# A change to a kernel

A Trainium2 kernel in raw Bass. Each change is traced through the code before it is run; then its result is given, and at the end why.

## The inputs

From the reference program:

~~~python
kernel_name = 'mk_gnn_ffn_d1_gnn_r8_933d51'
~~~

The reference program's inputs, by name, type and shape:

~~~text
x: float32 [1250, 512]
src: int32 [20000]
dst: int32 [20000]
L0_gnn_W_self: float32 [512, 512]
L0_gnn_W_neigh: float32 [512, 512]
L0_gnn_b: float32 [512]
L0_ffn_w_gate: float32 [1408, 512]
L0_ffn_w_up: float32 [1408, 512]
L0_ffn_w_down: float32 [512, 1408]
~~~

## The kernel

This version passes the check below. Parts that the changes do not touch are left out, as marked.

~~~python
from contextlib import ExitStack
import concourse.bass as bass
from concourse import mybir
F32 = mybir.dt.float32
F32R = mybir.dt.float32r
BF16 = mybir.dt.bfloat16
U16 = mybir.dt.uint16
I32 = mybir.dt.int32
ALU = mybir.AluOpType
ACT = mybir.ActivationFunctionType
P = 128
WIN = 48
ROUND = 12582912.0
LN_EPS = 1e-5
NORM_EPS = 1e-12
Q_EPS = 1e-5
SLOPE = 0.01
def gnn_ffn(nc, x, src, dst, w_self, w_neigh, bias, w_gate, w_up, w_down, out):
    N, D = x.shape
    E = src.shape[0]
    F = w_gate.shape[0]
    TP = 125
    NT = N // TP
    KD = D // P
    NF = F // P
    NC = -(-E // P)
    NCP = 160
    EPD = E // N
    STEP = P // EPD
    LEAD = (WIN - STEP) // 2
    NB = -(-N // WIN)
    assert (N, D, E, F) == (TP * NT, 512, EPD * N, 1408) and NC == 157 and WIN % STEP == 0
    HOT = 4
    RW = 4 * P
    RAWS = 4
    CH = [(0, 418), (418, 416), (834, 416)]
    CW = 424
# ... lines 38 to 47 left out
    used = {"small": 0}
    def place(name, shape, dt, region, offset=0):
        return nc.alloc_sbuf_tensor_at(name, shape, dt, offset=at[region] + offset)
    def small(name, shape, dt):
        width = {F32: 4, F32R: 4, I32: 4, BF16: 2, U16: 2}[dt]
        for n in shape[1:]:
            width *= n
        o = used["small"]
        used["small"] = o + -(-width // 32) * 32
        assert used["small"] <= 12288
        return place(name, shape, dt, "small", o)
    x_sb = place("x_sb", [TP, NT, D], F32, "x")
    tq_gu = place("tq_gu", [P, 2 * NF, D], BF16, "tq_gu")
    tq_d = place("tq_d", [P, KD, F], BF16, "tq_d")
    xnT = place("xnT", [P, NT, D], F32, "xz")
    z = place("z", [TP, NT, D], F32, "xz")
    raw = place("raw", [P, RAWS, RW], F32, "raw")
    w_sb = place("w_sb", [P, KD, 2 * D], F32, "w")
    hot_dst = place("hot_dst", [P, HOT, NT * WIN], BF16, "hot")
    hot_src = place("hot_src", [P, HOT, P], BF16, "hot", HOT * NT * WIN * 2)
    y_hi = place("y_hi", [TP, NT, D], F32R, "y")
    y_lo = place("y_lo", [TP, NT, D], F32R, "y", NT * D * 4)
    a_t = place("a_t", [TP, NT, N], F32R, "a")
# ... lines 71 to 79 left out
    HS = 4
# ... lines 81 to 91 left out
    ident_b = small("ident_b", [P, P], BF16)
    ones = small("ones", [P, P], F32)
    ones_r = small("ones_r", [P, 2], F32R)
    zeros = small("zeros", [P, P], BF16)
    eps = small("eps", [P, 1], F32)
    iota = small("iota", [P, 512], U16)
    win0 = small("win0", [P, NCP], F32)
    dst_f = small("dst_f", [P, NCP], F32)
    src_hi = small("src_hi", [P, NCP], F32)
    src_lo = small("src_lo", [P, NCP], F32)
    key = small("key", [P, NCP], F32)
    tmp = small("tmp", [P, NCP], F32)
# ... lines 104 to 106 left out
    bias_b = small("bias_b", [P, D], F32)
    absum = small("absum", [P, 132], F32)
    nscale = small("nscale", [P, 132], F32)
    th_hi = small("th_hi", [P, 132], F32)
    th_lo = small("th_lo", [P, 132], F32)
# ... lines 112 to 115 left out
    rdeg = small("rdeg", [P, NT], F32)
    ss = small("ss", [P, NT], F32)
# ... lines 118 to 120 left out
    sd1 = small("sd1", [P, NT], F32)
    rs1 = small("rs1", [P, NT], F32)
    hot_gen = place("hot_gen", [P, NT * 50], BF16, "hot")
    deg_sum = small("deg_sum", [P, NT], F32)
    blk0 = small("blk0", [P, 25], F32)
    xn = place("xn", [TP, 2, D], F32, "xn")
    junk = place("junk", [TP, D], F32, "raw")
    with ExitStack() as ctx:
        bank = [ctx.enter_context(nc.psum_tensor(f"bank{i}", [P, 512], F32)) for i in range(8)]
        def bf(i):
            return bank[i][:, :].bitcast(BF16)
        def sem(name):
            return ctx.enter_context(nc.semaphore(name))
        const_done = sem("const_done")
        edges_in = sem("edges_in")
        x_in = [sem(f"x_in{t}") for t in range(NT)]
        w_in = sem("w_in")
        raw_in = [sem(f"raw_in{i}") for i in range(RAWS)]
        out_done = sem("out_done")
        prep = sem("prep")
# ... lines 141 to 149 left out
        z_ready = sem("z_ready")
        yhi_done = sem("yhi_done")
        ylo_done = sem("ylo_done")
        z_done = sem("z_done")
        hot_made = sem("hot_made")
        hot_used = sem("hot_used")
        block_done = sem("block_done")
        block_out = sem("block_out")
        abs_done = sem("abs_done")
        scales = sem("scales")
        above = sem("above")
        ternary = sem("ternary")
        SLOTS = 8 * NT
        FIRST = 6
        def chunks_in(slot):
            def upto(s):
                return 0 if s < FIRST else min(NC, -(-NC * (s - FIRST + 1) // (SLOTS - FIRST)))
            return range(upto(slot - 1), upto(slot))
        def window(c):
            k, off = divmod(STEP * c - LEAD, WIN)
            parts = [(k, off, 0, WIN - off), (k + 1, 0, WIN - off, off)]
            return [p for p in parts if 0 <= p[0] < NB and p[3]]
        first_chunk = [min(c for c in range(NC) if any(p[0] == k for p in window(c))) for k in range(NB)]
        last_chunk = [max(c for c in range(NC) if any(p[0] == k for p in window(c))) for k in range(NB)]
        def blocks_ending(slot):
            return [k for k in range(NB) if last_chunk[k] in chunks_in(slot)]
        loads = []
# ... lines 177 to 183 left out
        job_load = [(l, i) for l, (_, n) in enumerate(loads) for i in range(n)]
        JOBS = len(job_load)
        load_end = [sum(n for _, n in loads[:l + 1]) for l in range(len(loads))]
        assert JOBS == 3 * NF * KD
        def tq_of(j):
            if j < 2 * NF * KD:
                return tq_gu[:, j // KD, (j % KD) * P:(j % KD + 1) * P]
            o, f = divmod(j - 2 * NF * KD, NF)
            return tq_d[:, o, f * P:(f + 1) * P]
        def raw_of(j):
            l, i = job_load[j]
            return raw[:, l % RAWS, i * P:(i + 1) * P]
        def jobs_in(slot, lag):
            def upto(s):
                return max(0, min(JOBS, -(-JOBS * (s - lag + 1) // (SLOTS - 6))))
            return range(upto(slot - 1), upto(slot))
        LN_GROUPS = [(0, 1), (1, 4), (4, NT)]
        GB, GC = 50, 32
        GK, GQ = N // GB, NCP // GC
# ... lines 203 to 205 left out
        gen_out = sem("gen_out")
        gen_sum = sem("gen_sum")
        gen_taken = sem("gen_taken")
        deg_ready = sem("deg_ready")
        rdeg_done = sem("rdeg_done")
        n_ready = sem("n_ready")
        hsum = sem("hsum")
        leaky = sem("leaky")
        squares = sem("squares")
# ... lines 215 to 225 left out
        UNITS = [(f, c) for f in range(NF) for c in range(len(CH))]
        NU = len(UNITS)
        LAG = 3
        TURN = ["G0", "U0", "D1", "G1", "U1", "D2", "G2", "U2", "D3", "G3", "U3", "D0"]
        BY_ACT = {"G0", "U0", "D1", "D2", "D3"}
# ... lines 231 to 237 left out
        RING = 7
# ... lines 239 to 253 left out
        def adds_to(u, o):
            return 3 * (u - 3) + o
        def took_sem(what):
            return act_took if what in BY_ACT else dve_took
        def bank_of(u, what):
            return bank[index[u, what] % RING]
        def general_dve(dve):
            any_outside = dve.value_load(flag[0:1, 0:1])
            with dve.If(any_outside):
                dve.wait_ge(block_out, NB)
                dve.wait_ge(hot_used, NC - 1)
                dve.sem_inc(gen_out, 1)
                dve.sem_inc(gen_taken, 1)
                for sweep in range(2):
                    with dve.Fori(0, GQ) as q:
                        with dve.Fori(0, GK) as k:
                            cs = bass.ds(q * GC, GC)
                            dve.drain()
                            dve.wait_ge(gen_sum, 1 + (sweep * GQ + q) * NT)
                            nc.vector.tensor_scalar(tmp[:, 0:GC], dst_f[:, cs], blk0[:, bass.ds(k, 1)], None, ALU.subtract)
                            dve.drain()
                            nc.vector.tensor_scalar(win0[:, 0:GC], tmp[:, 0:GC], 0.0, None, ALU.is_ge)
                            dve.drain()
                            nc.vector.scalar_tensor_tensor(out=win0[:, 0:GC], in0=tmp[:, 0:GC], scalar=float(GB - 1),
                                                           in1=win0[:, 0:GC], op0=ALU.is_le, op1=ALU.mult)
                            nc.vector.scalar_tensor_tensor(out=key[:, 0:GC], in0=src_hi[:, cs], scalar=float(GB),
                                                           in1=tmp[:, 0:GC], op0=ALU.mult, op1=ALU.add)
                            dve.drain()
                            nc.vector.scalar_tensor_tensor(out=tmp[:, 0:GC], in0=key[:, 0:GC], scalar=1.0, in1=win0[:, 0:GC],
                                                           op0=ALU.add, op1=ALU.mult)
                            dve.drain()
                            nc.vector.tensor_scalar(key[:, 0:GC], tmp[:, 0:GC], 1.0, None, ALU.subtract)
                            dve.drain()
                            nc.vector.tensor_copy(tmp[:, 0:GC], src_lo[:, cs])
                            dve.drain()
                            done = ((sweep * GQ + q) * GK + k) * GC
                            for j in range(GC):
                                dve.wait_ge(gen_used, 1 + done + j)
                                nc.vector.tensor_scalar(hot_src[:, 0, 0:TP], iota[:, 0:TP], tmp[:, j:j + 1], None, ALU.is_equal)
                                nc.vector.tensor_scalar(hot_gen[:, 0:NT * GB], iota[:, 0:NT * GB], key[:, j:j + 1], None,
                                                        ALU.is_equal).then_inc(gen_hot, 1)
                            dve.wait_ge(gen_used, 1 + done + GC)
                            for s in range(NT):
                                last = nc.vector.tensor_scalar(a_t[:, s, bass.ds(k * GB, GB)], bank[7][0:TP, s * GB:(s + 1) * GB],
                                                               1.0, None, ALU.mult)
                            last.then_inc(gen_out, 1)
                        for t in range(NT):
                            dve.wait_ge(gen_sum, 1 + (sweep * GQ + q) * NT + t + 1)
                            if sweep == 0:
                                nc.vector.tensor_copy(tmp[0:TP, 0:1], bank[6][0:TP, 0:1])
                                dve.drain()
                                nc.vector.tensor_tensor(deg_sum[0:TP, t:t + 1], deg_sum[0:TP, t:t + 1], tmp[0:TP, 0:1],
                                                        ALU.add).then_inc(gen_taken, 1)
                            else:
                                nc.vector.scalar_tensor_tensor(out=z[:, t, :], in0=bank[6][0:TP, :], scalar=deg_sum[0:TP, t:t + 1],
                                                               in1=z[:, t, :], op0=ALU.mult, op1=ALU.add).then_inc(gen_taken, 1)
                    if sweep == 0:
                        dve.drain()
                        nc.vector.tensor_scalar(rdeg[0:TP, :], deg_sum[0:TP, :], 1.0, None, ALU.max)
                        dve.drain()
                        nc.vector.reciprocal(deg_sum[0:TP, :], rdeg[0:TP, :])
                        dve.drain()
        def general_pe(pe):
            any_outside = pe.value_load(flag[0:1, 0:1])
            with pe.If(any_outside):
                pe.wait_ge(z_done, NT)
                pe.wait_ge(ylo_done, NT)
                pe.sem_inc(gen_used, 1)
                pe.sem_inc(gen_sum, 1)
                for sweep in range(2):
                    with pe.Fori(0, GQ) as q:
                        with pe.Fori(0, GK) as k:
                            done = ((sweep * GQ + q) * GK + k) * GC
                            pe.wait_ge(gen_out, 1 + (sweep * GQ + q) * GK + k)
                            for j in range(GC):
                                pe.wait_ge(gen_hot, done + j + 1)
                                nc.tensor.matmul(bank[7][0:TP, 0:NT * GB], hot_src[:, 0, 0:TP], hot_gen[:, 0:NT * GB],
                                                 start=j == 0, stop=j == GC - 1).then_inc(gen_used, 1)
                        pe.wait_ge(gen_out, 1 + (sweep * GQ + q + 1) * GK)
                        for t in range(NT):
                            pe.wait_ge(gen_taken, 1 + (sweep * GQ + q) * NT + t)
                            if sweep == 0:
                                for s in range(NT):
                                    last = nc.tensor.matmul(bank[6][0:TP, 0:2], a_t[:, s, t * TP:(t + 1) * TP], ones_r[0:TP, :],
                                                            start=s == 0, stop=s == NT - 1)
                            else:
                                for s in range(NT):
                                    for y in (y_hi, y_lo):
                                        last = nc.tensor.matmul(bank[6][0:TP, :], a_t[:, s, t * TP:(t + 1) * TP], y[:, s, :],
                                                                start=s == 0 and y is y_hi, stop=s == NT - 1 and y is y_lo)
                            last.then_inc(gen_sum, 1)
        block = ctx.enter_context(nc.Block())
        @block.sync
        def _(sp):
            sp.wait_ge(const_done, 1)
            for i, v in enumerate((src, dst)):
                sp.dma_start(e_i[:, 2 * i, :], v[0:P * P].rearrange("(c e) -> c e", e=P)).then_inc(edges_in, 16)
                n = E // P - P
                sp.dma_start(e_i[0:n, 2 * i + 1, :], v[P * P:(P + n) * P].rearrange("(c e) -> c e", e=P)).then_inc(edges_in, 16)
                sp.dma_start(e_i[n:n + 1, 2 * i + 1, 0:E - (P + n) * P],
                             v[(P + n) * P:E].rearrange("(c e) -> c e", c=1)).then_inc(edges_in, 16)
            for t in range(NT):
                sp.dma_start(x_sb[0:112, t, :], x[t * TP:t * TP + 112, :]).then_inc(x_in[t], 16)
                sp.dma_start(x_sb[112:TP, t, :], x[t * TP + 112:(t + 1) * TP, :]).then_inc(x_in[t], 16)
                if t == 0:
                    sp.dma_start(w_sb[:, :, 0:D], w_neigh.rearrange("(k p) n -> p k n", p=P)).then_inc(w_in, 16)
                    sp.dma_start(w_sb[:, :, D:2 * D], w_self.rearrange("(k p) n -> p k n", p=P)).then_inc(w_in, 16)
                    sp.dma_start(bias_b[:, :], bias.rearrange("(a n) -> a n", a=1).to_broadcast([P, D])).then_inc(w_in, 16)
            for l, (w, n) in enumerate(loads):
                if l >= RAWS:
                    sp.wait_ge(ternary, load_end[l - RAWS])
                sp.dma_start(raw[:, l % RAWS, 0:n * P], w).then_inc(raw_in[l % RAWS], 16)
            for t in range(NT):
                sp.wait_ge(o_done, t + 1)
                sp.dma_start(out[t * TP:t * TP + 112, :], o_sb[0:112, t, :]).then_inc(out_done, 16)
                sp.dma_start(out[t * TP + 112:(t + 1) * TP, :], o_sb[112:TP, t, :]).then_inc(out_done, 16)
            sp.wait_ge(out_done, 32 * NT)
        @block.gpsimd
        def _(pool):
            nc.gpsimd.memset(e_i[:], -1).then_inc(const_done, 1)
            nc.gpsimd.memset(ident[:], 1.0).then_inc(const_done, 1)
            nc.gpsimd.memset(ident_b[:], 1.0).then_inc(const_done, 1)
            pool.wait_ge(const_done, 3)
            for m in (ident, ident_b):
                nc.gpsimd.affine_select(out=m[:], in_=m[:], compare_op=ALU.is_equal, fill=0.0, base=0,
                                        pattern=[[-1, P]], channel_multiplier=1).then_inc(const_done, 1)
            nc.gpsimd.iota(win0[:], pattern=[[STEP, NCP]], base=-LEAD, channel_multiplier=0,
                           allow_small_or_imprecise_dtypes=True).then_inc(const_done, 1)
            nc.gpsimd.iota(iota[:], pattern=[[1, 512]], base=0, channel_multiplier=0,
                           allow_small_or_imprecise_dtypes=True).then_inc(const_done, 1)
            nc.gpsimd.iota(blk0[:], pattern=[[GB, GK]], base=0, channel_multiplier=0,
                           allow_small_or_imprecise_dtypes=True).then_inc(const_done, 1)
            nc.gpsimd.memset(ones[:], 1.0).then_inc(const_done, 1)
            nc.gpsimd.memset(zeros[:], 0.0).then_inc(const_done, 1)
            nc.gpsimd.memset(eps[:], LN_EPS).then_inc(const_done, 1)
            nc.gpsimd.memset(deg_sum[:], 0.0).then_inc(const_done, 1)
            step = 0
            for l, (_, n) in enumerate(loads):
                js = slice(load_end[l] - n, load_end[l])
                pool.wait_ge(abs_done, load_end[l])
                nc.gpsimd.tensor_scalar(nscale[:, js], absum[:, js], -1.0 / P, -Q_EPS, ALU.mult, ALU.add).then_inc(scales, 1)
                step += 1
                pool.wait_ge(scales, step)
                nc.gpsimd.tensor_scalar(th_hi[:, js], nscale[:, js], -0.5, 0.0, ALU.mult, ALU.add).then_inc(scales, 1)
                nc.gpsimd.tensor_scalar(th_lo[:, js], nscale[:, js], 0.5, 0.0, ALU.mult, ALU.add).then_inc(scales, 1)
                step += 2
                pool.wait_ge(scales, step)
                for j in range(js.start, js.stop):
                    nc.gpsimd.tensor_scalar(tq_of(j), raw_of(j), th_hi[:, j:j + 1], None, ALU.is_gt).then_inc(above, 1)
            for n in range(NU + LAG):
                if 1 <= n <= NU:
                    u = n - 1
                    w = CH[UNITS[u][1]][1]
                    pool.wait_ge(silu_done, u + 1)
                    pool.wait_ge(dve_took, took[u, "U3"])
                    if u >= 2:
                        pool.wait_ge(hlo_done, u - 1)
                    nc.gpsimd.tensor_tensor(hh[:, u % 2, 0:w], sg[:, u % 2, 0:w], u_acc[:, u % 2, 0:w], ALU.mult).then_inc(h_done, 1)
                if n >= LAG + 3:
                    u = n - LAG
                    s0, w = CH[UNITS[u][1]]
                    for o in range(1, KD):
                        pool.wait_ge(act_took, took[u, f"D{o}"])
                        if u >= 6:
                            pool.wait_ge(d_added, adds_to(u - 3, o))
                        to = acc[:, o, s0:s0 + w]
                        nc.gpsimd.tensor_tensor(to, to, d_one[:, o - 1, u % 2, 0:w], ALU.add).then_inc(d_added, 1)
        @block.scalar
        def _(act):
            def layernorm_root(g, ready, var, sdev, done):
                a, b = g
                act.wait_ge(ready, b)
                nc.scalar.activation(sdev[0:TP, a:b], var[0:TP, a:b, 1], ACT.Sqrt, bias=eps[0:TP, :]).then_inc(done, 1)
            act.wait_ge(const_done, 12)
            for slot in range(SLOTS + 8):
                t, i = divmod(slot, 8)
                if slot == 0:
                    layernorm_root(LN_GROUPS[0], stats, mv, sd, root)
                    act.wait_ge(xn_T, 1)
                    nc.scalar.activation(xnT[:, 0, 0:KD * TP], bank[3][:, 0:KD * TP], ACT.Copy).then_inc(xnT_done, 1)
                    layernorm_root(LN_GROUPS[1], stats, mv, sd, root)
                if slot == 4:
                    layernorm_root(LN_GROUPS[2], stats, mv, sd, root)
                if i == 1 and 1 <= t <= NT:
                    act.wait_ge(y_ready, t)
                    nc.scalar.activation(y_hi[:, t - 1, :], bank[4 + (t - 1) % 2][0:TP, :], ACT.Copy).then_inc(yhi_done, 1)
                if i == 5 and t + 1 < NT:
                    act.wait_ge(xn_T, t + 2)
                    nc.scalar.activation(xnT[:, t + 1, 0:KD * TP], bank[3][:, 0:KD * TP], ACT.Copy).then_inc(xnT_done, 1)
                if slot < SLOTS:
                    for j in jobs_in(slot, 0):
                        l, _ = job_load[j]
                        act.wait_ge(raw_in[l % RAWS], 16 * (l // RAWS + 1))
                        nc.scalar.activation(tq_of(j), raw_of(j), ACT.Abs, accum_out=absum[:, j:j + 1]).then_inc(abs_done, 1)
                    for k in blocks_ending(slot):
                        act.wait_ge(block_done, k + 1)
                        n = min(WIN, N - k * WIN)
                        nc.scalar.activation(
                            a_t[:, :, k * WIN:k * WIN + n],
                            bank[k % 3][0:TP, 0:NT * WIN].rearrange("p (s d) -> p s d", d=WIN)[:, :, 0:n],
                            ACT.Copy).then_inc(block_out, 1)
            for n in range(NT + 4):
                if n < NT:
                    act.wait_ge(leaky, n + 1)
                    if n >= 1:
                        act.wait_ge(squares, n)
                    nc.scalar.activation(junk[:], z[:, n, :], ACT.Square, accum_out=ss[0:TP, n:n + 1]).then_inc(squares, 1)
                    act.wait_ge(squares, n + 1)
                    nc.scalar.activation(nrm[0:TP, n:n + 1], ss[0:TP, n:n + 1], ACT.Sqrt).then_inc(norms, 1)
                if 1 <= n <= NT:
                    act.wait_ge(stats1, n)
                    nc.scalar.activation(sd1[0:TP, n - 1:n], mv1[0:TP, n - 1:n, 1], ACT.Sqrt, bias=eps[0:TP, :]).then_inc(root1, 1)
                if 3 <= n < NT + 3:
                    t = n - 3
                    act.wait_ge(x1n_T, t + 1)
                    nc.scalar.activation(x1nT[:, :, t * TP:(t + 1) * TP],
                                         bank[4 + t % 2][:, 0:KD * TP].rearrange("p (k s) -> p k s", k=KD),
                                         ACT.Copy).then_inc(x1nT_done, 1)
            def ternary_out(f, down):
                act.wait_ge(t_ready, 2 * f + 1 + down)
                if not down:
                    if f >= 2:
                        act.wait_ge(piece_ready, index[3 * (f - 2) + 2, "U3"] + 1)
                    nc.scalar.activation(t_gu[:, f % 2, :, :].rearrange("p a d -> p (a d)"), bf(7)[:, 0:2 * D],
                                         ACT.Copy).then_inc(t_done, 1)
                else:
                    if f >= 2:
                        act.wait_ge(piece_ready, index[3 * (f - 2) + 2, "D0"] + 1)
                    nc.scalar.activation(t_d[:, f % 2, :], bf(7)[:, 0:D], ACT.Copy).then_inc(t_done, 1)
# ... lines 483 to 488 left out
            def take(u, what, to):
                f, c = UNITS[u]
                n = CH[c][1]
                k = int(what[1])
                j = {"G": 4 * f + k, "U": 4 * NF + 4 * f + k, "D": 8 * NF + NF * k + f}[what[0]]
                act.wait_ge(piece_ready, index[u, what] + 1)
                nc.scalar.activation(to, bank_of(u, what)[:, 0:n], ACT.Copy, scale=nscale[:, j:j + 1]).then_inc(act_took, 1)
# ... lines 496 to 533 left out
        def _(dve):
            steps = [0]
            def link(ins):
                steps[0] += 1
                ins.then_inc(prep, 1)
                dve.wait_ge(prep, steps[0])
            def normalize(t):
                if t >= 2:
                    dve.wait_ge(xn_T, t - 1)
                nc.vector.tensor_scalar(xn[:, t % 2, :], x_sb[:, t, :], mv[0:TP, t, 0:1], rs[0:TP, t:t + 1],
                                        ALU.subtract, ALU.mult).then_inc(normed, 1)
            def statistics(g):
                for t in range(*g):
                    dve.wait_ge(x_in[t], 32)
                    nc.vector.bn_stats(bn[0:TP, t, :], x_sb[:, t, :]).then_inc(bn_done, 1)
                for t in range(*g):
                    dve.wait_ge(bn_done, t + 1)
                    nc.vector.bn_aggr(mv[0:TP, t, :], bn[0:TP, t, :]).then_inc(stats, 1)
            def reciprocals(i):
                a, b = LN_GROUPS[i]
                dve.wait_ge(root, i + 1)
                nc.vector.reciprocal(rs[0:TP, a:b], sd[0:TP, a:b]).then_inc(rstd, 1)
                dve.wait_ge(rstd, i + 1)
            dve.wait_ge(const_done, 12)
            nc.vector.tensor_copy(ones_r[:], ones[:, 0:2]).then_inc(prep, 1)
            steps[0] += 1
            dve.wait_ge(edges_in, 96)
# ... lines 561 to 565 left out
            srcs, dsts = bank[5][:, 0:NCP], bank[5][:, NCP:2 * NCP]
            nc.vector.tensor_copy(dst_f[:], dsts).then_inc(prep, 1)
            steps[0] += 1
            link(nc.vector.tensor_scalar(tmp[:], srcs, (TP - 1) / 2, 1.0 / TP, ALU.subtract, ALU.mult))
# ... lines 570 to 585 left out
            for slot in range(SLOTS + 8):
# ... lines 587 to 593 left out
                if i == 2 and 1 <= t <= NT:
                    dve.wait_ge(yhi_done, t)
                    nc.vector.tensor_tensor(y_lo[:, t - 1, :], bank[4 + (t - 1) % 2][0:TP, :],
                                            y_hi[:, t - 1, :].bitcast(F32), ALU.subtract).then_inc(ylo_done, 1)
                if i == 3 and 1 <= t <= NT:
                    dve.wait_ge(z_ready, t)
                    if t == 1:
                        dve.wait_ge(w_in, 48)
                    nc.vector.tensor_tensor(z[:, t - 1, :], bank[6 + (t - 1) % 2][0:TP, :], bias_b[0:TP, :],
                                            ALU.add).then_inc(z_done, 1)
                if slot < SLOTS:
                    for c in chunks_in(slot):
                        if c >= HOT:
                            dve.wait_ge(hot_used, c - HOT + 1)
                        nc.vector.tensor_scalar(hot_src[:, c % HOT, 0:TP], iota[:, 0:TP], src_lo[:, c:c + 1], None, ALU.is_equal)
                        nc.vector.tensor_scalar(hot_dst[:, c % HOT, :], iota[:, 0:NT * WIN], key[:, c:c + 1], None,
                                                ALU.is_equal).then_inc(hot_made, 1)
                for j in jobs_in(slot, 4):
                    dve.wait_ge(above, j + 1)
                    nc.vector.scalar_tensor_tensor(out=tq_of(j), in0=raw_of(j), scalar=th_lo[:, j:j + 1], in1=tq_of(j),
                                                   op0=ALU.is_lt, op1=ALU.subtract).then_inc(ternary, 1)
            general_dve(dve)
            dve.wait_ge(deg_ready, 1)
            nc.vector.tensor_scalar(rdeg[0:TP, :], bank[2][0:TP, 0:2 * NT].rearrange("p (t a) -> p t a", a=2)[:, :, 0],
                                    1.0, None, ALU.max).then_inc(rdeg_done, 1)
            dve.wait_ge(rdeg_done, 1)
            nc.vector.reciprocal(rs[0:TP, :], rdeg[0:TP, :]).then_inc(rdeg_done, 1)
            dve.wait_ge(rdeg_done, 2)
            nc.vector.tensor_scalar(rdeg[0:TP, :], rs[0:TP, :], good[0:TP, :], None, ALU.mult).then_inc(rdeg_done, 1)
            dve.wait_ge(rdeg_done, 3)
            for n in range(NT + 2):
                if n < NT:
                    dve.wait_ge(n_ready, n + 1)
                    nc.vector.scalar_tensor_tensor(out=z[:, n, :], in0=bank[n % 2][0:TP, :], scalar=rdeg[0:TP, n:n + 1],
                                                   in1=z[:, n, :], op0=ALU.mult, op1=ALU.add).then_inc(hsum, 1)
                if 1 <= n <= NT:
                    t = n - 1
                    dve.wait_ge(norms, t + 1)
                    nc.vector.tensor_scalar(nrm[0:TP, t:t + 1], nrm[0:TP, t:t + 1], NORM_EPS, None, ALU.max).then_inc(inv_done, 1)
                    dve.wait_ge(inv_done, 2 * t + 1)
                    nc.vector.reciprocal(inv[0:TP, t:t + 1], nrm[0:TP, t:t + 1]).then_inc(inv_done, 1)
                    if n < NT:
                        dve.wait_ge(hsum, n + 1)
                        nc.vector.scalar_tensor_tensor(out=z[:, n, :], in0=z[:, n, :], scalar=SLOPE, in1=z[:, n, :],
                                                       op0=ALU.mult, op1=ALU.max).then_inc(leaky, 1)
                    dve.wait_ge(inv_done, 2 * t + 2)
                    nc.vector.scalar_tensor_tensor(out=x_sb[:, t, :], in0=z[:, t, :], scalar=inv[0:TP, t:t + 1],
# ... lines 641 to 701 left out
        def _(pe):
            def transpose_xn(t, ready, to, done):
                pe.wait_ge(ready, t + 1)
                for k in range(KD):
                    last = nc.tensor.transpose(to[:, k * TP:(k + 1) * TP], xn[:, t % 2, k * P:(k + 1) * P], ident[0:TP, 0:TP])
                last.then_inc(done, 1)
            def add_chunk(c):
                pe.wait_ge(hot_made, c + 1)
                parts = window(c)
                for k, d0, w0, n in parts:
                    if c == first_chunk[k] and k >= 3:
                        pe.wait_ge(block_out, k - 2)
                    last = nc.tensor.matmul(
                        bank[k % 3][0:TP, 0:NT * WIN].rearrange("p (s d) -> p s d", d=WIN)[:, :, d0:d0 + n],
                        hot_src[:, c % HOT, 0:TP],
                        hot_dst[:, c % HOT, :].rearrange("p (s d) -> p s d", d=WIN)[:, :, w0:w0 + n],
                        start=c == first_chunk[k], stop=c == last_chunk[k], skip_group_check=True)
                    if c == last_chunk[k]:
                        last.then_inc(block_done, 1)
                    elif (k, d0, w0, n) == parts[-1]:
                        last.then_inc(hot_used, 1)
            pe.wait_ge(const_done, 12)
            pe.wait_ge(prep, 2)
            for i, (rows, col) in enumerate(((P, 0), (32, P), (P, NCP), (32, NCP + P))):
                last = nc.tensor.transpose(bank[5][:, col:col + rows], e_f[0:rows, i, :], ident[0:rows, 0:rows])
            last.then_inc(edges_T, 1)
            transpose_xn(0, normed, bank[3], xn_T)
            for slot in range(SLOTS):
                t, i = divmod(slot, 8)
                if i == 0:
                    pe.wait_ge(xnT_done, t + 1)
                    if t == 0:
                        pe.wait_ge(w_in, 48)
                    if t >= 2:
                        pe.wait_ge(ylo_done, t - 1)
                if i == 4 and t >= 2:
                    pe.wait_ge(z_done, t - 1)
                if slot == 4:
                    pe.wait_ge(prep, 9)
                    nc.tensor.matmul(bank[6][:, 0:1], ones[:], inside[:], start=True, stop=True).then_inc(edges_T, 1)
                    pe.wait_ge(prep, 14)
                k, half = i % 4, i // 4
                to = bank[(6 if half else 4) + t % 2]
                last = nc.tensor.matmul(to[0:TP, :], xnT[:, t, k * TP:(k + 1) * TP], w_sb[:, k, half * D:(half + 1) * D],
                                        start=k == 0, stop=k == KD - 1)
                if k == KD - 1:
                    last.then_inc(z_ready if half else y_ready, 1)
                if i == 4 and t + 1 < NT:
                    transpose_xn(t + 1, normed, bank[3], xn_T)
                for c in chunks_in(slot):
                    add_chunk(c)
            general_pe(pe)
            pe.wait_ge(block_out, NB)
            pe.wait_ge(prep, 1)
            for t in range(NT):
                for s in range(NT):
                    last = nc.tensor.matmul(bank[2][0:TP, 2 * t:2 * t + 2], a_t[:, s, t * TP:(t + 1) * TP], ones_r[0:TP, :],
                                            start=s == 0, stop=s == NT - 1, skip_group_check=True)
            last.then_inc(deg_ready, 1)
            pe.wait_ge(ylo_done, NT)
            for n in range(NT + 3):
                if n < NT:
                    if n >= 2:
                        pe.wait_ge(hsum, n - 1)
                    for s in range(NT):
                        for y in (y_hi, y_lo):
                            last = nc.tensor.matmul(bank[n % 2][0:TP, :], a_t[:, s, n * TP:(n + 1) * TP], y[:, s, :],
                                                    start=s == 0 and y is y_hi, stop=s == NT - 1 and y is y_lo)
                    last.then_inc(n_ready, 1)
                if 3 <= n:
                    t = n - 3
                    if t >= 2:
                        pe.wait_ge(x1nT_done, t - 1)
                    if t == 0:
                        pe.wait_ge(z_done, NT)
                    transpose_xn(t, normed1, bank[4 + t % 2], x1n_T)
            def ternary_in(f, down):
                pe.wait_ge(ternary, JOBS)
                if 2 * f + down:
                    pe.wait_ge(t_done, 2 * f + down)
                if not down:
                    for a in range(2):
                        for k in range(KD):
                            last = nc.tensor.transpose(bf(7)[:, a * D + k * P:a * D + (k + 1) * P],
                                                       tq_gu[:, a * NF + f, k * P:(k + 1) * P], ident_b[:])
                else:
                    for o in range(KD):
                        last = nc.tensor.transpose(bf(7)[:, o * P:(o + 1) * P], tq_d[:, o, f * P:(f + 1) * P], ident_b[:])
                last.then_inc(t_ready, 1)
            ternary_in(0, 0)
            ternary_in(0, 1)
# ... lines 793 to 835 left out
_INS = ["x", "src", "dst", "L0_gnn_W_self", "L0_gnn_W_neigh", "L0_gnn_b", "L0_ffn_w_gate", "L0_ffn_w_up", "L0_ffn_w_down"]
def kernel(**inputs):
# ... lines 838 to 842 left out
    for name in _INS:
        a = np.ascontiguousarray(inputs[name])
        arrays[f"in_{name}"] = a
        args.append(nc.dram_tensor(f"in_{name}", a.shape, mybir.dt.from_np(a.dtype), kind="ExternalInput").ap())
    shape = arrays["in_x"].shape
    args.append(nc.dram_tensor("out_x", shape, F32, kind="ExternalOutput").ap())
# ... lines 849 to 852 left out
~~~

## The check

Each version is built for the chip and then run in the instruction-level simulator with its race detector on. The run must end, and the outputs must be finite and agree with the reference within bounds. A version can fail by a data race, a semaphore race, a deadlock, NaN or inf, wrong values, a read of memory that it has not written, or a refusal by the build. The simulator fills memory that was never written with NaN and refuses most reads of bytes that still belong to an earlier tile.

## Change 1, to the kernel above

~~~diff
--- before.py
+++ after.py
@@ -54,7 +54,7 @@
             width *= n
         o = used["small"]
         used["small"] = o + -(-width // 32) * 32
-        assert used["small"] <= 12288
+        assert used["small"] <= 12288, 0
         return place(name, shape, dt, "small", o)
     x_sb = place("x_sb", [TP, NT, D], F32, "x")
     tq_gu = place("tq_gu", [P, 2 * NF, D], BF16, "tq_gu")
@@ -64,7 +64,10 @@
     raw = place("raw", [P, RAWS, RW], F32, "raw")
     w_sb = place("w_sb", [P, KD, 2 * D], F32, "w")
     hot_dst = place("hot_dst", [P, HOT, NT * WIN], BF16, "hot")
-    hot_src = place("hot_src", [P, HOT, P], BF16, "hot", HOT * NT * WIN * 2)
+    SB, SBS = 8, 3
+    hot_src = place("hot_src", [P, SBS, SB, P], BF16, "tq_d")
+    deg_row = place("deg_row", [2, N], F32, "w")
+    below = place("below", [P, 4 * P], BF16, "hot", HOT * NT * WIN * 2)
     y_hi = place("y_hi", [TP, NT, D], F32R, "y")
     y_lo = place("y_lo", [TP, NT, D], F32R, "y", NT * D * 4)
     a_t = place("a_t", [TP, NT, N], F32R, "a")
@@ -92,7 +95,6 @@
     ident_b = small("ident_b", [P, P], BF16)
     ones = small("ones", [P, P], F32)
     ones_r = small("ones_r", [P, 2], F32R)
-    zeros = small("zeros", [P, P], BF16)
     eps = small("eps", [P, 1], F32)
     iota = small("iota", [P, 512], U16)
     win0 = small("win0", [P, NCP], F32)
@@ -121,10 +123,10 @@
     sd1 = small("sd1", [P, NT], F32)
     rs1 = small("rs1", [P, NT], F32)
     hot_gen = place("hot_gen", [P, NT * 50], BF16, "hot")
+    src_gen = place("src_gen", [P, P], BF16, "hot", 1024)
     deg_sum = small("deg_sum", [P, NT], F32)
     blk0 = small("blk0", [P, 25], F32)
     xn = place("xn", [TP, 2, D], F32, "xn")
-    junk = place("junk", [TP, D], F32, "raw")
     with ExitStack() as ctx:
         bank = [ctx.enter_context(nc.psum_tensor(f"bank{i}", [P, 512], F32)) for i in range(8)]
         def bf(i):
@@ -150,7 +152,9 @@
         z_ready = sem("z_ready")
         yhi_done = sem("yhi_done")
         ylo_done = sem("ylo_done")
+        z_out = sem("z_out")
         z_done = sem("z_done")
+        src_wide = sem("src_wide")
         hot_made = sem("hot_made")
         hot_used = sem("hot_used")
         block_done = sem("block_done")
@@ -159,6 +163,8 @@
         scales = sem("scales")
         above = sem("above")
         ternary = sem("ternary")
+        below_done = sem("below_done")
+        ternary_d = sem("ternary_d")
         SLOTS = 8 * NT
         FIRST = 6
         def chunks_in(slot):
@@ -193,9 +199,10 @@
         def raw_of(j):
             l, i = job_load[j]
             return raw[:, l % RAWS, i * P:(i + 1) * P]
+        GU_JOBS, GU_LOADS = 2 * NF * KD, 2 * NF
         def jobs_in(slot, lag):
             def upto(s):
-                return max(0, min(JOBS, -(-JOBS * (s - lag + 1) // (SLOTS - 6))))
+                return max(0, min(GU_JOBS, -(-GU_JOBS * (s - lag + 1) // (SLOTS - 6))))
             return range(upto(slot - 1), upto(slot))
         LN_GROUPS = [(0, 1), (1, 4), (4, NT)]
         GB, GC = 50, 32
@@ -206,6 +213,8 @@
         gen_out = sem("gen_out")
         gen_sum = sem("gen_sum")
         gen_taken = sem("gen_taken")
+        deg_rows = sem("deg_rows")
+        deg_row_out = sem("deg_row_out")
         deg_ready = sem("deg_ready")
         rdeg_done = sem("rdeg_done")
         n_ready = sem("n_ready")
@@ -289,7 +298,7 @@
                             done = ((sweep * GQ + q) * GK + k) * GC
                             for j in range(GC):
                                 dve.wait_ge(gen_used, 1 + done + j)
-                                nc.vector.tensor_scalar(hot_src[:, 0, 0:TP], iota[:, 0:TP], tmp[:, j:j + 1], None, ALU.is_equal)
+                                nc.vector.tensor_scalar(src_gen[:, 0:TP], iota[:, 0:TP], tmp[:, j:j + 1], None, ALU.is_equal)
                                 nc.vector.tensor_scalar(hot_gen[:, 0:NT * GB], iota[:, 0:NT * GB], key[:, j:j + 1], None,
                                                         ALU.is_equal).then_inc(gen_hot, 1)
                             dve.wait_ge(gen_used, 1 + done + GC)
@@ -327,7 +336,7 @@
                             pe.wait_ge(gen_out, 1 + (sweep * GQ + q) * GK + k)
                             for j in range(GC):
                                 pe.wait_ge(gen_hot, done + j + 1)
-                                nc.tensor.matmul(bank[7][0:TP, 0:NT * GB], hot_src[:, 0, 0:TP], hot_gen[:, 0:NT * GB],
+                                nc.tensor.matmul(bank[7][0:TP, 0:NT * GB], src_gen[:, 0:TP], hot_gen[:, 0:NT * GB],
                                                  start=j == 0, stop=j == GC - 1).then_inc(gen_used, 1)
                         pe.wait_ge(gen_out, 1 + (sweep * GQ + q + 1) * GK)
                         for t in range(NT):
@@ -360,7 +369,9 @@
                     sp.dma_start(w_sb[:, :, D:2 * D], w_self.rearrange("(k p) n -> p k n", p=P)).then_inc(w_in, 16)
                     sp.dma_start(bias_b[:, :], bias.rearrange("(a n) -> a n", a=1).to_broadcast([P, D])).then_inc(w_in, 16)
             for l, (w, n) in enumerate(loads):
-                if l >= RAWS:
+                if l >= GU_LOADS + RAWS:
+                    sp.wait_ge(ternary_d, l - GU_LOADS - RAWS + 1)
+                elif l >= RAWS:
                     sp.wait_ge(ternary, load_end[l - RAWS])
                 sp.dma_start(raw[:, l % RAWS, 0:n * P], w).then_inc(raw_in[l % RAWS], 16)
             for t in range(NT):
@@ -384,22 +395,45 @@
             nc.gpsimd.iota(blk0[:], pattern=[[GB, GK]], base=0, channel_multiplier=0,
                            allow_small_or_imprecise_dtypes=True).then_inc(const_done, 1)
             nc.gpsimd.memset(ones[:], 1.0).then_inc(const_done, 1)
-            nc.gpsimd.memset(zeros[:], 0.0).then_inc(const_done, 1)
             nc.gpsimd.memset(eps[:], LN_EPS).then_inc(const_done, 1)
             nc.gpsimd.memset(deg_sum[:], 0.0).then_inc(const_done, 1)
-            step = 0
-            for l, (_, n) in enumerate(loads):
-                js = slice(load_end[l] - n, load_end[l])
+            step = [0]
+            def scales_of(l):
+                js = slice(load_end[l] - loads[l][1], load_end[l])
                 pool.wait_ge(abs_done, load_end[l])
                 nc.gpsimd.tensor_scalar(nscale[:, js], absum[:, js], -1.0 / P, -Q_EPS, ALU.mult, ALU.add).then_inc(scales, 1)
-                step += 1
-                pool.wait_ge(scales, step)
+                pool.wait_ge(scales, step[0] + 1)
                 nc.gpsimd.tensor_scalar(th_hi[:, js], nscale[:, js], -0.5, 0.0, ALU.mult, ALU.add).then_inc(scales, 1)
                 nc.gpsimd.tensor_scalar(th_lo[:, js], nscale[:, js], 0.5, 0.0, ALU.mult, ALU.add).then_inc(scales, 1)
-                step += 2
-                pool.wait_ge(scales, step)
-                for j in range(js.start, js.stop):
+                step[0] += 3
+                pool.wait_ge(scales, step[0])
+                return range(js.start, js.stop)
+            for slot in range(SLOTS + 8):
+                t, i = divmod(slot, 8)
+                for j in jobs_in(slot, 1):
+                    l, g = job_load[j]
+                    if g == loads[l][1] - 1:
+                        for jj in scales_of(l):
+                            nc.gpsimd.tensor_scalar(tq_of(jj), raw_of(jj), th_hi[:, jj:jj + 1], None, ALU.is_gt).then_inc(above, 1)
+                if i == 4 and 1 <= t <= NT:
+                    if t == 1:
+                        pool.wait_ge(w_in, 48)
+                    pool.wait_ge(z_out, t)
+                    nc.gpsimd.tensor_tensor(z[:, t - 1, :], z[:, t - 1, :], bias_b[0:TP, :], ALU.add).then_inc(z_done, 1)
+            for l in range(GU_LOADS, len(loads)):
+                n = loads[l][1]
+                js = scales_of(l)
+                if l > GU_LOADS:
+                    pool.wait_ge(ternary_d, l - GU_LOADS)
+                for i, j in enumerate(js):
                     nc.gpsimd.tensor_scalar(tq_of(j), raw_of(j), th_hi[:, j:j + 1], None, ALU.is_gt).then_inc(above, 1)
+                    nc.gpsimd.tensor_scalar(below[:, i * P:(i + 1) * P], raw_of(j), th_lo[:, j:j + 1], None,
+                                            ALU.is_lt).then_inc(below_done, 1)
+                pool.wait_ge(above, js.stop)
+                pool.wait_ge(below_done, js.stop - GU_JOBS)
+                o, f = divmod(js.start - GU_JOBS, NF)
+                to = tq_d[:, o, f * P:(f + n) * P]
+                nc.gpsimd.tensor_tensor(to, below[:, 0:n * P], to, ALU.subtract).then_inc(ternary_d, 1)
             for n in range(NU + LAG):
                 if 1 <= n <= NU:
                     u = n - 1
@@ -424,9 +458,26 @@
                 a, b = g
                 act.wait_ge(ready, b)
                 nc.scalar.activation(sdev[0:TP, a:b], var[0:TP, a:b, 1], ACT.Sqrt, bias=eps[0:TP, :]).then_inc(done, 1)
-            act.wait_ge(const_done, 12)
+            def spread_src(b):
+                if b >= SBS:
+                    act.wait_ge(hot_used, SB * (b - SBS + 1))
+                n = min(SB, NC - SB * b)
+                nc.scalar.activation(hot_src[:, b % SBS, 0:n, 0:TP],
+                                     src_lo[:, SB * b:SB * b + n, None].to_broadcast([P, n, TP]), ACT.Copy).then_inc(src_wide, 1)
+            def batches_in(slot):
+                cs = chunks_in(slot + 3)
+                return [c // SB for c in cs if c % SB == 0]
+            def abs_of(j):
+                l, _ = job_load[j]
+                act.wait_ge(raw_in[l % RAWS], 16 * (l // RAWS + 1))
+                nc.scalar.activation(tq_of(j), raw_of(j), ACT.Abs, accum_out=absum[:, j:j + 1]).then_inc(abs_done, 1)
+            act.wait_ge(const_done, 11)
             for slot in range(SLOTS + 8):
                 t, i = divmod(slot, 8)
+                if slot == 3:
+                    act.wait_ge(prep, 5)
+                for b in batches_in(slot):
+                    spread_src(b)
                 if slot == 0:
                     layernorm_root(LN_GROUPS[0], stats, mv, sd, root)
                     act.wait_ge(xn_T, 1)
@@ -437,14 +488,15 @@
                 if i == 1 and 1 <= t <= NT:
                     act.wait_ge(y_ready, t)
                     nc.scalar.activation(y_hi[:, t - 1, :], bank[4 + (t - 1) % 2][0:TP, :], ACT.Copy).then_inc(yhi_done, 1)
+                if i == 2 and 1 <= t <= NT:
+                    act.wait_ge(z_ready, t)
+                    nc.scalar.activation(z[:, t - 1, :], bank[6 + (t - 1) % 2][0:TP, :], ACT.Copy).then_inc(z_out, 1)
                 if i == 5 and t + 1 < NT:
                     act.wait_ge(xn_T, t + 2)
                     nc.scalar.activation(xnT[:, t + 1, 0:KD * TP], bank[3][:, 0:KD * TP], ACT.Copy).then_inc(xnT_done, 1)
                 if slot < SLOTS:
                     for j in jobs_in(slot, 0):
-                        l, _ = job_load[j]
-                        act.wait_ge(raw_in[l % RAWS], 16 * (l // RAWS + 1))
-                        nc.scalar.activation(tq_of(j), raw_of(j), ACT.Abs, accum_out=absum[:, j:j + 1]).then_inc(abs_done, 1)
+                        abs_of(j)
                     for k in blocks_ending(slot):
                         act.wait_ge(block_done, k + 1)
                         n = min(WIN, N - k * WIN)
@@ -452,12 +504,19 @@
                             a_t[:, :, k * WIN:k * WIN + n],
                             bank[k % 3][0:TP, 0:NT * WIN].rearrange("p (s d) -> p s d", d=WIN)[:, :, 0:n],
                             ACT.Copy).then_inc(block_out, 1)
+            for c, (s0, n) in enumerate(CH):
+                act.wait_ge(deg_rows, c + 1)
+                nc.scalar.activation(deg_row[:, s0:s0 + n], bank[1 + c][0:2, 0:n], ACT.Copy).then_inc(deg_row_out, 1)
             for n in range(NT + 4):
+                if n < len(loads) - GU_LOADS:
+                    l = GU_LOADS + n
+                    for j in range(load_end[l] - loads[l][1], load_end[l]):
+                        abs_of(j)
                 if n < NT:
                     act.wait_ge(leaky, n + 1)
                     if n >= 1:
                         act.wait_ge(squares, n)
-                    nc.scalar.activation(junk[:], z[:, n, :], ACT.Square, accum_out=ss[0:TP, n:n + 1]).then_inc(squares, 1)
+                    nc.scalar.activation(bank[3][0:TP, :], z[:, n, :], ACT.Square, accum_out=ss[0:TP, n:n + 1]).then_inc(squares, 1)
                     act.wait_ge(squares, n + 1)
                     nc.scalar.activation(nrm[0:TP, n:n + 1], ss[0:TP, n:n + 1], ACT.Sqrt).then_inc(norms, 1)
                 if 1 <= n <= NT:
@@ -554,7 +613,7 @@
                 dve.wait_ge(root, i + 1)
                 nc.vector.reciprocal(rs[0:TP, a:b], sd[0:TP, a:b]).then_inc(rstd, 1)
                 dve.wait_ge(rstd, i + 1)
-            dve.wait_ge(const_done, 12)
+            dve.wait_ge(const_done, 11)
             nc.vector.tensor_copy(ones_r[:], ones[:, 0:2]).then_inc(prep, 1)
             steps[0] += 1
             dve.wait_ge(edges_in, 96)
@@ -595,17 +654,15 @@
                     dve.wait_ge(yhi_done, t)
                     nc.vector.tensor_tensor(y_lo[:, t - 1, :], bank[4 + (t - 1) % 2][0:TP, :],
                                             y_hi[:, t - 1, :].bitcast(F32), ALU.subtract).then_inc(ylo_done, 1)
-                if i == 3 and 1 <= t <= NT:
-                    dve.wait_ge(z_ready, t)
-                    if t == 1:
-                        dve.wait_ge(w_in, 48)
-                    nc.vector.tensor_tensor(z[:, t - 1, :], bank[6 + (t - 1) % 2][0:TP, :], bias_b[0:TP, :],
-                                            ALU.add).then_inc(z_done, 1)
                 if slot < SLOTS:
                     for c in chunks_in(slot):
+                        if c % SB == 0:
+                            b, n = c // SB, min(SB, NC - c)
+                            dve.wait_ge(src_wide, b + 1)
+                            nc.vector.tensor_tensor(hot_src[:, b % SBS, 0:n, 0:TP], iota[:, None, 0:TP].to_broadcast([P, n, TP]),
+                                                    hot_src[:, b % SBS, 0:n, 0:TP], ALU.is_equal)
                         if c >= HOT:
                             dve.wait_ge(hot_used, c - HOT + 1)
-                        nc.vector.tensor_scalar(hot_src[:, c % HOT, 0:TP], iota[:, 0:TP], src_lo[:, c:c + 1], None, ALU.is_equal)
                         nc.vector.tensor_scalar(hot_dst[:, c % HOT, :], iota[:, 0:NT * WIN], key[:, c:c + 1], None,
                                                 ALU.is_equal).then_inc(hot_made, 1)
                 for j in jobs_in(slot, 4):
@@ -614,8 +671,7 @@
                                                    op0=ALU.is_lt, op1=ALU.subtract).then_inc(ternary, 1)
             general_dve(dve)
             dve.wait_ge(deg_ready, 1)
-            nc.vector.tensor_scalar(rdeg[0:TP, :], bank[2][0:TP, 0:2 * NT].rearrange("p (t a) -> p t a", a=2)[:, :, 0],
-                                    1.0, None, ALU.max).then_inc(rdeg_done, 1)
+            nc.vector.tensor_scalar(rdeg[0:TP, :], bank[2][0:TP, 0:NT], 1.0, None, ALU.max).then_inc(rdeg_done, 1)
             dve.wait_ge(rdeg_done, 1)
             nc.vector.reciprocal(rs[0:TP, :], rdeg[0:TP, :]).then_inc(rdeg_done, 1)
             dve.wait_ge(rdeg_done, 2)
@@ -624,6 +680,7 @@
             for n in range(NT + 2):
                 if n < NT:
                     dve.wait_ge(n_ready, n + 1)
+                    dve.wait_ge(z_done, n + 1)
                     nc.vector.scalar_tensor_tensor(out=z[:, n, :], in0=bank[n % 2][0:TP, :], scalar=rdeg[0:TP, n:n + 1],
                                                    in1=z[:, n, :], op0=ALU.mult, op1=ALU.add).then_inc(hsum, 1)
                 if 1 <= n <= NT:
@@ -713,14 +770,14 @@
                         pe.wait_ge(block_out, k - 2)
                     last = nc.tensor.matmul(
                         bank[k % 3][0:TP, 0:NT * WIN].rearrange("p (s d) -> p s d", d=WIN)[:, :, d0:d0 + n],
-                        hot_src[:, c % HOT, 0:TP],
+                        hot_src[:, c // SB % SBS, c % SB, 0:TP],
                         hot_dst[:, c % HOT, :].rearrange("p (s d) -> p s d", d=WIN)[:, :, w0:w0 + n],
                         start=c == first_chunk[k], stop=c == last_chunk[k], skip_group_check=True)
                     if c == last_chunk[k]:
                         last.then_inc(block_done, 1)
                     elif (k, d0, w0, n) == parts[-1]:
                         last.then_inc(hot_used, 1)
-            pe.wait_ge(const_done, 12)
+            pe.wait_ge(const_done, 11)
             pe.wait_ge(prep, 2)
             for i, (rows, col) in enumerate(((P, 0), (32, P), (P, NCP), (32, NCP + P))):
                 last = nc.tensor.transpose(bank[5][:, col:col + rows], e_f[0:rows, i, :], ident[0:rows, 0:rows])
@@ -735,7 +792,7 @@
                     if t >= 2:
                         pe.wait_ge(ylo_done, t - 1)
                 if i == 4 and t >= 2:
-                    pe.wait_ge(z_done, t - 1)
+                    pe.wait_ge(z_out, t - 1)
                 if slot == 4:
                     pe.wait_ge(prep, 9)
                     nc.tensor.matmul(bank[6][:, 0:1], ones[:], inside[:], start=True, stop=True).then_inc(edges_T, 1)
@@ -753,16 +810,22 @@
             general_pe(pe)
             pe.wait_ge(block_out, NB)
             pe.wait_ge(prep, 1)
-            for t in range(NT):
+            for c, (s0, n) in enumerate(CH):
                 for s in range(NT):
-                    last = nc.tensor.matmul(bank[2][0:TP, 2 * t:2 * t + 2], a_t[:, s, t * TP:(t + 1) * TP], ones_r[0:TP, :],
-                                            start=s == 0, stop=s == NT - 1, skip_group_check=True)
-            last.then_inc(deg_ready, 1)
+                    last = nc.tensor.matmul(bank[1 + c][0:2, 0:n], ones_r[0:TP, :], a_t[:, s, s0:s0 + n],
+                                            start=s == 0, stop=s == NT - 1)
+                last.then_inc(deg_rows, 1)
             pe.wait_ge(ylo_done, NT)
             for n in range(NT + 3):
                 if n < NT:
                     if n >= 2:
                         pe.wait_ge(hsum, n - 1)
+                    if n == 1:
+                        pe.wait_ge(deg_row_out, len(CH))
+                        for t in range(NT):
+                            last = nc.tensor.matmul(bank[2][0:TP, t:t + 1], deg_row[0:1, t * TP:(t + 1) * TP], ones[0:1, 0:1],
+                                                    start=True, stop=True, skip_group_check=True)
+                        last.then_inc(deg_ready, 1)
                     for s in range(NT):
                         for y in (y_hi, y_lo):
                             last = nc.tensor.matmul(bank[n % 2][0:TP, :], a_t[:, s, n * TP:(n + 1) * TP], y[:, s, :],
@@ -772,11 +835,11 @@
                     t = n - 3
                     if t >= 2:
                         pe.wait_ge(x1nT_done, t - 1)
-                    if t == 0:
-                        pe.wait_ge(z_done, NT)
                     transpose_xn(t, normed1, bank[4 + t % 2], x1n_T)
             def ternary_in(f, down):
-                pe.wait_ge(ternary, JOBS)
+                pe.wait_ge(ternary, GU_JOBS)
+                if down:
+                    pe.wait_ge(ternary_d, len(loads) - GU_LOADS)
                 if 2 * f + down:
                     pe.wait_ge(t_done, 2 * f + down)
                 if not down:
~~~

### Trace

1. Hunks in order.
- The `small` assert gains a message.
- `hot_src` becomes [P,3,8,128] BF16 in region `tq_d`. `deg_row` is placed in `w`, and `below` in `hot` at byte 3840.
- `zeros` and `junk` go. `src_gen` is placed in `hot` at byte 1024.
- New semaphores: `z_out`, `src_wide`, `below_done`, `ternary_d`, `deg_rows`, `deg_row_out`.
- `jobs_in` covers only `GU_JOBS` = 88. The general path uses `src_gen`.
- sync: raw reloads of the down part wait on `ternary_d`.
- gpsimd: a slot loop for gate/up thresholds and the bias add, then a down loop that finishes the ternary values itself.
- scalar: `spread_src`, the z evacuation, the degree row copy, down `abs_of`, and Square output to `bank[3]`.
- vector: the z add goes, `hot_src` is compared in batches, degrees come from `bank[2][:, 0:NT]`, and a `z_done` wait is added.
- tensor: new `hot_src` index, `z_out` wait, degree rows in banks 1 to 3, columns in bank 2, the `z_done` NT wait removed, split ternary waits.

2. Constants. The increments on `const_done` are three memsets, two selects, three iotas, then `ones`, `eps`, `deg_sum`: 11. All three waits say 11.

3. Placement. `hot_src` takes 3·8·128·2 = 6144 bytes of `tq_d`'s 11264. `deg_row` takes 5000 of `w_sb`'s 16384. `below` takes 1024 bytes, exactly the old `hot_src` spot after 4·480·2 = 3840. `hot_gen` is 1000 bytes, so `src_gen` at 1024 clears it. Lines placing other tensors are left out, so later tenants of `hot`, `raw` and `w` cannot be checked.

4. Do down jobs overwrite a live `hot_src`? ScalarE's down `abs_of` sits after `act.wait_ge(deg_rows, c + 1)`. Those matmuls follow every `add_chunk` on TensorE, and the Trainium skill (TensorE page) says matmuls complete in program order. Closed.

5. `hot_src` rotation. N = 1250, E = 20000, STEP 8, LEAD 20. Batches are b = 0..19, the last with 5 chunks. For b = 3 the wait is `hot_used` ≥ 8, meaning chunks 0 to 7, exactly batch 0. For b = 19 it is 136. Only chunk 156 withholds `hot_used`: its last part, block 26, ends there. The total is 156, so 136 is reachable. VectorE waits `src_wide` b+1 before its in-place compare, and `hot_made` follows on a later VectorE instruction. Integers 0 to 124 are exact in BF16, and both operands are SBUF.

6. Can the spreads deadlock? Chunks run at 157/74, about 2.1 per slot. ScalarE at slot s spreads the batch first needed at s+3 and waits for a chunk 17 before that batch's first, about slot s−5. TensorE at s−5 needs only ScalarE work at or before that slot: `xnT_done` from 8(t−1)+5, `z_out` from 8(t−1)+2, and `block_out` for a block ended some three slots earlier. No cycle.

7. Who writes `src_lo` before the first spread? `batches_in(3)` = [0], since `chunks_in(6)` is 0..2. The guard is `act.wait_ge(prep, 5)`. Printed increments: `ones_r` 1; `e_f` by 2, since TensorE waits `prep` 2 before transposing it; `dst_f` 3; `tmp` 4. The quotient must then be rounded into `src_hi` before `src_lo` can subtract it, so `src_lo` looks like number 6, one beyond this wait. Does another wait cover it? At slot 0 ScalarE runs `layernorm_root(LN_GROUPS[1], ...)`, which waits `stats` 4. If VectorE issues that group's statistics after the linked `src_lo` step, the read is ordered. The statistics calls and the `src_lo` line are left out. This stays open.

8. Gate/up jobs: 88 over 74 slots. VectorE's lag 4 reaches job 4l when gpsimd's lag 1 has reached at least three jobs further, so the whole load is thresholded within that slot. ScalarE's abs of load l needs `ternary` 4(l−3), about seven slots earlier. No cycle. At slot 79, 80·88/74 exceeds 88, so all jobs are issued.

9. Down loads. The expected split is 4, 4, 3 per row block, 12 loads, with `len(loads)` = 34; the list itself is left out. ScalarE takes n = 0..11 of its 14 trips. Load 22 waits `ternary` 76. Load 26 waits `ternary_d` 1, freeing the slot of load 22; load 33 waits 8, freeing load 29. gpsimd waits `above` at js.stop and `below_done` at js.stop − 88 before subtracting, and `ternary_d` before reusing `below`. below − above has the sign used by the gate/up path. Closed.

10. z. ScalarE writes z[t−1], which shares bytes with xnT[t−1], after `z_ready` t, the last matmul reading that xnT. gpsimd adds the bias after `z_out` t, touching SBUF only, after `w_in` 48. VectorE then waits `z_done` n+1. TensorE reuses banks 6 and 7 after `z_out` t−1. The last transpose needs `normed1` 10, which follows z 9, so dropping the NT wait loses nothing visible.

11. Degrees. `ones_r` [125,2] is stationary, and moving widths 418, 416, 416 each fit a bank. Bank 3's last reader was covered by `xnT_done` 10. ScalarE copies each row, and TensorE waits `deg_row_out` 3 before column matmuls in bank 2 and before writing bank 1 for n = 1. The n = 0 product uses bank 0. Each column has its own start, which clears bits but not data (PSUM page), and nothing accumulates there. `deg_ready` then releases VectorE. No circular wait: n = 0 needs no `hsum`.

12. Square now writes fp32 into bank 3, legal for ScalarE. Could the FFN ring reach bank 3 first? TensorE's transpose of t = 9 needs the norm of tile 9, hence `squares` 10, and ring matmuls come after it. ScalarE's own bank 3 read precedes, ordered by `leaky`, which needs `deg_ready`. Closed.

13. `ternary_in(0, 0)` may now run before the down values finish. It reads `tq_gu` only. `ternary_in(0, 1)` waits `ternary_d` 12 before later work. Where `t_gu` lies is left out.

14. Weighing. Counts, banks, rotations and waits close in the printed lines. The riskiest new access is ScalarE's first read of `src_lo`, guarded by `prep` 5 and probably truly covered by the `stats` 4 wait at slot 0. If that cover is missing, the failure is a data race, or a read of memory that it has not written if ScalarE's read runs first. The forecast leans to a pass, with that race as the main alternative.

Verdict before the run: it passes the check (chance of passing: 62 in 100).

### Result

The version passed the check.

## Why change 1 passed

A near version failed with a data race:

~~~text
RaceCondition: Single-core race (core 0)
WRITE(junk_115) without proper synchronization with prior op WRITE(raw_54) that updates raw_in0 to 112, but this WRITE only waited on raw_in0 >= 96. The prior op is SDMA packets on HWDGE queue of SP (qSPDynamicHW) engines 0,1,2,3,4,5,6,7,8,9,10,11,12,13,14,15 (#53 on engine 0).
Prior Instruction I-194 :  SP DMACopy wait:S[ternary]>=84 out=[dt.float32@raw_54_set:[[2048, 128], [1, 384]]] in=[dt.float32@in_L0_ffn_w_down_set+1024:[[1408, 128], [1, 384]]] queue=qSPDynamicHW mode=Copy oob_is_err=True cce_op=AluOpType.bypass single_packet=False ant_dge_precooked=True  update:S[raw_in0]+=16
[cut]
~~~

From that version to this one:

~~~diff
--- before.py
+++ after.py
@@ -128,5 +128,4 @@
     blk0 = small("blk0", [P, 25], F32)
     xn = place("xn", [TP, 2, D], F32, "xn")
-    junk = place("junk", [TP, D], F32, "raw")
     with ExitStack() as ctx:
         bank = [ctx.enter_context(nc.psum_tensor(f"bank{i}", [P, 512], F32)) for i in range(8)]
@@ -518,5 +517,5 @@
                     if n >= 1:
                         act.wait_ge(squares, n)
-                    nc.scalar.activation(junk[:], z[:, n, :], ACT.Square, accum_out=ss[0:TP, n:n + 1]).then_inc(squares, 1)
+                    nc.scalar.activation(bank[3][0:TP, :], z[:, n, :], ACT.Square, accum_out=ss[0:TP, n:n + 1]).then_inc(squares, 1)
                     act.wait_ge(squares, n + 1)
                     nc.scalar.activation(nrm[0:TP, n:n + 1], ss[0:TP, n:n + 1], ACT.Sqrt).then_inc(norms, 1)
~~~

The easiest place to break was the scratch output of the Square. Change 1 moves the down-projection abs work into ScalarE's later loop, so loads into `raw` are still in flight while Squares run. ScalarE now writes `bank[3][0:TP, :]` instead of `junk`, which lay in region `raw`.

The near version kept `junk`. Its message pairs that write with I-194, a 384-column load that raises `raw_in0` to 112. Since 112 = 16·7, that is load 24, issued after `ternary` ≥ 84. The writer had only seen `raw_in0` ≥ 96, which is load 20. The ordering rule comes from the message; the Trainium skill agrees that a DMA has landed only at its full semaphore count. Before the change, ScalarE ran every abs job, with its `raw_in` wait, ahead of the Squares. `leaky` also followed VectorE's last read of `raw`.

Bank 3 is free in that window. TensorE's degree row is its last matmul there before the FFN, and ScalarE copies it out before `deg_row_out` reaches 3. `pe.wait_ge(deg_row_out, len(CH))` precedes `deg_ready`, which VectorE awaits before any `leaky`. The x1n transposes use banks 4 and 5. The FFN ring comes after them; its own lines are partly left out.

On a chip. No chip run of this version is shown, and a pass in the simulator leaves that open.

The trace in hindsight. The forecast was right. Step 12 decided the risky place: it showed that bank 3 is free for the Square through `leaky` and `deg_ready`. The trace never asked why `junk` had to leave `raw`; steps 1 and 9 list the removal and the late reloads without joining them, so the main hazard was closed only from the bank side. The order doubt in step 7 is settled as far as the race detector sees, though "looks like number 6" remains a guess. Step 9's 4, 4, 3 split rested on a left-out list; the message's 384 columns and offset 1024 fit load 24 as the third piece. Steps 3 and 13 rested on left-out placements.

To carry over. When loads into a rotating buffer are moved to a later phase, check every scratch tensor placed over that buffer whose safety came from the loads having finished, and check the new scratch place against its last reader and next writer.
